# Re-pipelining the score, softmax and transpose stages one graph ahead, and moving the second layer's stored z and its W product to plain float32

A Trainium2 kernel in raw Bass, reviewed for correctness before it was run.

## The reference

~~~python
import numpy as np
import jax
import jax.numpy as jnp
def _softmax(x, axis=-1):
    return jax.nn.softmax(x, axis=axis)
def _gelu(x):
    return jax.nn.gelu(x, approximate=True)
def _silu(x):
    return jax.nn.silu(x)
def _sigmoid(x):
    return jax.nn.sigmoid(x)
def _layernorm(x, axis=-1, eps=1e-05):
    m = jnp.mean(x, axis=axis, keepdims=True)
    v = jnp.var(x, axis=axis, keepdims=True)
    return (x - m) / jnp.sqrt(v + eps)
def _scatter_add(tgt, idx, src, axis=0):
    return tgt.at[idx].add(src)
def _segment_sum(src, seg, n):
    return jax.ops.segment_sum(src, seg, n)
kernel_name = 'mk_adj_resnorm_d2_adj_r2_8cf2d1'
def setup_inputs(seed: int=0):
    np.random.seed(seed)
    _w = jnp.asarray
    def _rec_inputs():
        import jax
        import jax.numpy as jnp
        _gk = jax.random.key(seed)
        x = 7.22e-05 + 1 * jax.random.normal(jax.random.fold_in(_gk, 1), (16, 512, 256), jnp.float32)
        _a = jax.random.bernoulli(jax.random.fold_in(_gk, 2), 0.015625, (16, 512, 512))
        _a = jnp.logical_or(_a, jnp.swapaxes(_a, -1, -2))
        _a = jnp.logical_or(_a, jnp.eye(512, dtype=bool))
        adj = _a.astype(jnp.int32)
        return (x, adj)
    x, adj = _rec_inputs()
    def _L0_gnn_setup():
        import jax, jax.numpy as jnp
        import numpy as np
        ALPHA = 0.2
        NEG_INF = -1000000000.0
        key = jax.random.key(seed)
        k1, k2, k3, k4 = jax.random.split(key, 4)
        B, N, IN, OUT = (8, 1024, 256, 32)
        graph_input = jax.random.normal(k1, (B, N, IN), dtype=jnp.float32)
        adj = jax.random.randint(k2, (B, N, N), 0, 2, dtype=jnp.int32)
        W_fc = jax.random.normal(k3, (OUT, IN), dtype=jnp.float32) * (1.0 / np.sqrt(IN))
        W_attn = jax.random.normal(k4, (1, 2 * OUT), dtype=jnp.float32) * (1.0 / np.sqrt(2 * OUT))
        return {'graph_input': graph_input, 'adj': adj, 'W_fc': W_fc, 'W_attn': W_attn}
    _L0_gnn_all = _L0_gnn_setup()
    _L0_gnn_in = {k: v for k, v in _L0_gnn_all.items() if k in ('W_fc', 'W_attn')}
    del _L0_gnn_all
    def _L1_gnn_setup():
        import jax, jax.numpy as jnp
        import numpy as np
        EPS = 1e-12
        key = jax.random.key(seed)
        k1, k2 = jax.random.split(key)
        B, T, D = (8, 1024, 256)
        x = jax.random.normal(k1, (B, T, D), dtype=jnp.float32)
        adj = jax.random.randint(k2, (B, T, T), 0, 2, dtype=jnp.int32)
        return {'x': x, 'adj': adj}
    _L1_gnn_all = _L1_gnn_setup()
    _L1_gnn_in = {k: v for k, v in _L1_gnn_all.items() if k in ()}
    del _L1_gnn_all
    return {'x': x, 'adj': adj, 'L0_gnn_W_fc': _L0_gnn_in['W_fc'], 'L0_gnn_W_attn': _L0_gnn_in['W_attn']}
def reference(x, adj, L0_gnn_W_fc, L0_gnn_W_attn):
    import jax
    import jax.numpy as jnp
    def _L0_gnn_ref(graph_input, adj, W_fc, W_attn):
        import jax, jax.numpy as jnp
        import numpy as np
        ALPHA = 0.2
        NEG_INF = -1000000000.0
        h = jnp.einsum('bni,oi->bno', graph_input, W_fc)
        out_dim = W_fc.shape[0]
        a1 = W_attn[0, :out_dim]
        a2 = W_attn[0, out_dim:]
        f1 = jnp.einsum('bno,o->bn', h, a1)
        f2 = jnp.einsum('bno,o->bn', h, a2)
        scores = jax.nn.leaky_relu(f1[:, :, None] + f2[:, None, :], negative_slope=ALPHA)
        scores = jnp.where(adj == 0, NEG_INF, scores)
        attn = jax.nn.softmax(scores, axis=2)
        h_prime = jnp.einsum('bnm,bmi->bni', attn, graph_input)
        return jax.nn.elu(h_prime)
    def _L1_gnn_ref(x, adj):
        import jax, jax.numpy as jnp
        import numpy as np
        EPS = 1e-12
        a_d = adj.astype(jnp.float32)
        nrm = jnp.sqrt(jnp.maximum(jnp.sum(x * x, axis=-1, keepdims=True), EPS))
        xn = x / nrm
        a_s = jnp.einsum('btd,bsd->bts', xn, xn)
        a = jnp.einsum('bts,bsr->btr', a_s, a_d)
        out = jnp.einsum('btr,brd->btd', a, x)
        return out
    x = _layernorm(x + _L0_gnn_ref(x, adj, L0_gnn_W_fc, L0_gnn_W_attn), axis=-1)
    x = _layernorm(x + _L1_gnn_ref(x, adj), axis=-1)
    return x
_drawn_inputs = setup_inputs
def setup_inputs(seed=0):
    import zlib
    import numpy as np
    out = dict(_drawn_inputs(seed))
    spreads = {}
    factors = {}
    for name, (base, spread) in spreads.items():
        noise = np.random.default_rng([zlib.crc32(name.encode()), seed]).standard_normal(out[name].shape)
        drawn = base * np.exp(spread * noise) if base else spread * noise
        out[name] = jnp.asarray(drawn.astype(out[name].dtype))
    for name, factor in factors.items():
        out[name] = (out[name] * factor).astype(out[name].dtype)
    return out
~~~

## The kernel before

This version passed the check below.

~~~python
from contextlib import ExitStack
import numpy as np
import concourse.bass as bass
from concourse import mybir
F32 = mybir.dt.float32
F32R = mybir.dt.float32r
BF16 = mybir.dt.bfloat16
ACT = mybir.ActivationFunctionType
ALU = mybir.AluOpType
P = 128
SLOPE = 0.2
UNIT = 2.0 ** -80
LOWEST = -3e38
LN_EPS = 1e-5
NORM_EPS = 1e-12
NBUF = 3
def program(nc, x, adj, w_fc, w_attn, out):
    B, N, D = x.shape
    O = w_fc.shape[0]
    NC = N // P
    DC = D // P
    HEAD = 3
    LOOPS = (B - 2 - HEAD) // NBUF
    TAIL = HEAD + LOOPS * NBUF
    x_rows = x.rearrange("b (c p) d -> b p c d", p=P)
    adj_rows = adj.rearrange("b (c p) m -> b p c m", p=P)
    out_rows = out.rearrange("b (c p) d -> b p c d", p=P)
    with ExitStack() as ctx:
        def sb(name, shape, dt):
            return ctx.enter_context(nc.sbuf_tensor(name, shape, dt))
        def psum(name):
            return ctx.enter_context(nc.psum_tensor(name, [P, 512], F32))
        def sem(name):
            return ctx.enter_context(nc.semaphore(name))
        ident = sb("ident", [P, P], F32)
        minus_half = sb("minus_half", [P, NC], F32)
        wfc = sb("wfc", [O, D], F32)
        attn_cols = sb("attn_cols", [O, 2], F32)
        attn_wide = sb("attn_wide", [O, 2, P], F32)
        v_bcast = sb("v_bcast", [P, 2, D], F32)
        x_sb = [sb(f"x_sb{n}", [P, NC, D], F32) for n in range(NBUF)]
        x_hi = [sb(f"x_hi{n}", [P, NC, D], F32R) for n in range(NBUF)]
        x_lo = [sb(f"x_lo{n}", [P, NC, D], F32R) for n in range(NBUF)]
        adj_sb = [sb(f"adj_sb{n}", [P, NC, N], F32R) for n in range(NBUF)]
        xn = [sb(f"xn{n}", [P, NC, D], F32) for n in range(NBUF)]
        xn_hi = [sb(f"xn_hi{n}", [P, NC, D], F32R) for n in range(NBUF)]
        xn_lo = [sb(f"xn_lo{n}", [P, NC, D], F32R) for n in range(NBUF)]
        nrm = [sb(f"nrm{n}", [P, NC], F32) for n in range(NBUF)]
        f = [sb(f"f{n}", [P, 2, NC], F32) for n in range(NBUF)]
        scale2 = [sb(f"scale2_{n}", [P, NC], F32) for n in range(NBUF)]
        bias2 = [sb(f"bias2_{n}", [P, NC], F32) for n in range(NBUF)]
        y2 = [sb(f"y2_{n}", [P, NC, D], F32) for n in range(NBUF)]
        neg_max = [sb(f"neg_max{n}", [P, NC], F32) for n in range(NBUF)]
        den = [sb(f"den{n}", [P, NC], F32) for n in range(NBUF)]
        rden = [sb(f"rden{n}", [P, NC], F32) for n in range(NBUF)]
        f2_row = sb("f2_row", [P, N], F32)
        neg_base = sb("neg_base", [P, NC, N], F32)
        score_sb = sb("score_sb", [P, NC, N], F32)
        prob = sb("prob", [P, NC, N], F32)
        probT_hi = sb("probT_hi", [P, NC, N], F32R)
        probT_lo = sb("probT_lo", [P, NC, N], F32R)
        exp_h = sb("exp_h", [P, NC, D], F32)
        relu_h = sb("relu_h", [P, NC, D], F32)
        z_hi = sb("z_hi", [P, NC, D], F32R)
        z_lo = sb("z_lo", [P, NC, D], F32R)
        xnT = sb("xnT", [P, DC, N], F32)
        w_sb = sb("w_sb", [P, DC, D], F32)
        o_sb = sb("o_sb", [P, NC, D], F32)
        product = sb("product", [P, 2, NC, D], BF16)
        row_max = sb("row_max", [P, NC], F32)
        stats = sb("stats", [P, NC, 6], F32)
        mv = sb("mv", [P, NC, 2], F32)
        stats2 = sb("stats2", [P, NC, 6], F32)
        mv2 = sb("mv2", [P, NC, 2], F32)
        ve = sb("ve", [P, NC], F32)
        rstd = sb("rstd", [P, NC], F32)
        rstd_sq = sb("rstd_sq", [P, NC], F32)
        ss = sb("ss", [P, NC], F32)
        ss_floor = sb("ss_floor", [P, NC], F32)
        rnrm = sb("rnrm", [P, NC], F32)
        xn_scale = sb("xn_scale", [P, NC], F32)
        neg_mean = sb("neg_mean", [P, NC], F32)
        xn_bias = sb("xn_bias", [P, NC], F32)
        neg_mean2 = sb("neg_mean2", [P, NC], F32)
        ve2 = sb("ve2", [P, NC], F32)
        ps_f2 = psum("ps_f2")
        ps_probT = [psum(f"ps_probT{n}") for n in range(2)]
        ps_h = [psum(f"ps_h{n}") for n in range(2)]
        ps_l1 = [psum(f"ps_l1_{n}") for n in range(3)]
        Z0, XT0, W0, O0 = 0, NC, NC + DC, NC + 2 * DC
        TILES = 2 * NC + 2 * DC
        assert TILES % 3 == 0
        wfc_in = sem("wfc_in")
        x_in = [sem(f"x_in{n}") for n in range(NBUF)]
        adj_in = [sem(f"adj_in{n}") for n in range(NBUF)]
        out_stored = sem("out_stored")
        consts = sem("consts")
        attn_wide_ok = sem("attn_wide_ok")
        ps_v_ok = sem("ps_v_ok")
        v_ok = sem("v_ok")
        f_ok = sem("f_ok")
        x_hi_ok = sem("x_hi_ok")
        x_lo_ok = sem("x_lo_ok")
        f2_bcast = sem("f2_bcast")
        score_ok = sem("score_ok")
        neg_base_ok = sem("neg_base_ok")
        neg_max_ok = sem("neg_max_ok")
        f2_row_ok = sem("f2_row_ok")
        relu_z_ok = sem("relu_z_ok")
        prob_ok = sem("prob_ok")
        rden_ok = sem("rden_ok")
        probT_ps = sem("probT_ps")
        probT_hi_ok = sem("probT_hi_ok")
        probT_lo_ok = sem("probT_lo_ok")
        h_ps = sem("h_ps")
        elu_ok = sem("elu_ok")
        q_ok = sem("q_ok")
        y_ok = sem("y_ok")
        stats_ok = sem("stats_ok")
        mv_ok = sem("mv_ok")
        norm_step = sem("norm_step")
        norm_ok = sem("norm_ok")
        xn_ok = sem("xn_ok")
        xn_hi_ok = sem("xn_hi_ok")
        xn_lo_ok = sem("xn_lo_ok")
        z_ps = sem("z_ps")
        z_hi_ok = sem("z_hi_ok")
        z_lo_ok = sem("z_lo_ok")
        xnT_ps = sem("xnT_ps")
        xnT_ok = sem("xnT_ok")
        w_ps = sem("w_ps")
        w_ok = sem("w_ok")
        o_ps = sem("o_ps")
        y2_ok = sem("y2_ok")
        stats2_ok = sem("stats2_ok")
        mv2_ok = sem("mv2_ok")
        norm2_step = sem("norm2_step")
        norm2_ok = sem("norm2_ok")
        o_ok = sem("o_ok")
        block = ctx.enter_context(nc.Block())
        def run_steps(eng, step):
            for i in range(HEAD):
                step(i, i // NBUF, i % NBUF, i > 0, True)
            with eng.Fori(0, LOOPS) as j:
                for u in range(NBUF):
                    step(j * NBUF + (HEAD + u), j + (HEAD + u) // NBUF, (HEAD + u) % NBUF, True, True)
            for i in range(TAIL, B):
                step(i, i // NBUF, i % NBUF, True, i + 1 < B)
            for i in range(B, B + 2):
                step(i, i // NBUF, i % NBUF, i == B, False)
        def is_graph(i):
            return not isinstance(i, int) or 0 <= i < B
        @block.sync
        def _(sp):
            def load_x(i, n):
                sp.dma_start(x_sb[n][:], x_rows[i]).then_inc(x_in[n], 16)
            sp.dma_start(wfc[:], w_fc).then_inc(wfc_in, 16)
            for k in range(2):
                sp.dma_start(attn_cols[:, k:k + 1], w_attn[0, k * O:(k + 1) * O].rearrange("(o u) -> o u", u=1),
                             ).then_inc(wfc_in, 16)
            load_x(0, 0)
            load_x(1, 1)
            def step(i, r, n, layer1, prep):
                if (i + 2 < B) if isinstance(i, int) else True:
                    if layer1:
                        sp.wait_ge(y_ok, i)
                    load_x(i + 2, (n + 2) % NBUF)
                if is_graph(i - 2):
                    sp.wait_ge(o_ok, i - 1)
                    sp.dma_start(out_rows[i - 2], o_sb[:]).then_inc(out_stored, 16)
            run_steps(sp, step)
            sp.wait_ge(out_stored, 16 * B)
        @block.gpsimd
        def _(pool):
            def load_adj(i, n):
                pool.dma_start(adj_sb[n][:], adj_rows[i]).then_inc(adj_in[n], 16)
            load_adj(0, 0)
            load_adj(1, 1)
            pool.memset(ident[:], 0.0).then_inc(consts, 1)
            pool.memset(minus_half[:], -0.5).then_inc(consts, 1)
            pool.wait_ge(consts, 2)
            pool.affine_select(out=ident[:], in_=ident[:], compare_op=ALU.not_equal, fill=1.0, base=0,
                               pattern=[[-1, P]], channel_multiplier=1).then_inc(consts, 1)
            pool.wait_ge(consts, 3)
            def split_x(i, n):
                pool.wait_ge(x_hi_ok, i + 1)
                pool.tensor_tensor(x_lo[n][:], x_sb[n][:], x_hi[n][:].bitcast(F32),
                                   ALU.subtract).then_inc(x_lo_ok, 1)
            def split_xn(i, n):
                pool.wait_ge(xn_hi_ok, i + 1)
                pool.tensor_tensor(xn_lo[n][:], xn[n][:], xn_hi[n][:].bitcast(F32),
                                   ALU.subtract).then_inc(xn_lo_ok, 1)
            def residual(i):
                pool.wait_ge(q_ok, i + 1)
                pool.tensor_tensor(relu_h[:], relu_h[:], exp_h[:], ALU.add).then_inc(y_ok, 1)
            def norms(i, n):
                t = 8 * i
                pool.wait_ge(mv_ok, i + 1)
                pool.nop(nofuse=True)
                pool.tensor_scalar(ve[:], mv[:, :, 1], LN_EPS, 1.0, ALU.add, ALU.mult).then_inc(norm_step, 1)
                pool.tensor_scalar(neg_mean[:], mv[:, :, 0], -1.0, 1.0, ALU.mult, ALU.mult).then_inc(norm_step, 1)
                pool.wait_ge(norm_step, t + 2)
                pool.tensor_tensor(rstd[:], ve[:], minus_half[:], ALU.pow).then_inc(norm_step, 1)
                pool.wait_ge(norm_step, t + 3)
                pool.tensor_tensor(rstd_sq[:], rstd[:], rstd[:], ALU.mult).then_inc(norm_step, 1)
                pool.wait_ge(norm_step, t + 4)
                pool.tensor_tensor(ss[:], rstd_sq[:], mv[:, :, 1], ALU.mult).then_inc(norm_step, 1)
                pool.wait_ge(norm_step, t + 5)
                pool.nop(nofuse=True)
                pool.tensor_scalar(ss_floor[:], ss[:], float(D), NORM_EPS, ALU.mult, ALU.max).then_inc(norm_step, 1)
                pool.wait_ge(norm_step, t + 6)
                pool.tensor_tensor(rnrm[:], ss_floor[:], minus_half[:], ALU.pow).then_inc(norm_step, 1)
                pool.wait_ge(norm_step, t + 7)
                if is_graph(i - 1):
                    pool.wait_ge(xn_ok, i)
                pool.tensor_tensor(xn_scale[:], rstd[:], rnrm[:], ALU.mult).then_inc(norm_step, 1)
                pool.tensor_tensor(nrm[n][:], ss_floor[:], rnrm[:], ALU.mult)
                pool.wait_ge(norm_step, t + 8)
                pool.tensor_tensor(xn_bias[:], xn_scale[:], neg_mean[:], ALU.mult).then_inc(norm_ok, 1)
            def norms2(b, n):
                t = 3 * b
                pool.wait_ge(mv2_ok, b + 1)
                pool.nop(nofuse=True)
                pool.tensor_scalar(ve2[:], mv2[:, :, 1], LN_EPS, 1.0, ALU.add, ALU.mult).then_inc(norm2_step, 1)
                pool.tensor_scalar(neg_mean2[:], mv2[:, :, 0], -1.0, 1.0, ALU.mult, ALU.mult).then_inc(norm2_step, 1)
                pool.wait_ge(norm2_step, t + 2)
                pool.tensor_tensor(scale2[n][:], ve2[:], minus_half[:], ALU.pow).then_inc(norm2_step, 1)
                pool.wait_ge(norm2_step, t + 3)
                pool.tensor_tensor(bias2[n][:], scale2[n][:], neg_mean2[:], ALU.mult).then_inc(norm2_ok, 1)
            split_x(0, 0)
            def step(i, r, n, layer1, prep):
                l = (n - 1) % NBUF
                if is_graph(i - 1):
                    split_xn(i - 1, l)
                if prep:
                    split_x(i + 1, (n + 1) % NBUF)
                if is_graph(i):
                    residual(i)
                if (i + 2 < B) if isinstance(i, int) else True:
                    if layer1:
                        pool.wait_ge(z_ps, NC * i)
                    load_adj(i + 2, (n + 2) % NBUF)
                if is_graph(i):
                    norms(i, n)
                if layer1:
                    norms2(i - 1, l)
            run_steps(pool, step)
        @block.vector
        def _(dve):
            dve.wait_ge(wfc_in, 48)
            for k in range(2):
                last = nc.vector.tensor_copy(attn_wide[:, k, :], attn_cols[:, k:k + 1].to_broadcast([O, P]))
            last.then_inc(attn_wide_ok, 1)
            dve.wait_ge(ps_v_ok, 1)
            nc.vector.tensor_scalar(v_bcast[:, 0, :], ps_f2[:, 0:D], (1.0 - SLOPE) * UNIT, None,
                                    ALU.mult).then_inc(v_ok, 1)
            nc.vector.tensor_scalar(v_bcast[:, 1, :], ps_f2[:, D:2 * D], SLOPE * UNIT, None,
                                    ALU.mult).then_inc(v_ok, 1)
            dve.wait_ge(v_ok, 2)
            def node_scores(i, r, n, half):
                dve.wait_ge(x_in[n], 16 * (r + 1))
                if is_graph(i - 1):
                    dve.wait_ge(f_ok, i)
                for k in [half]:
                    for c in range(NC):
                        last = nc.vector.tensor_tensor_reduce(
                            out=product[:, k, c, :], in0=x_sb[n][:, c, :], in1=v_bcast[:, k, :], scale=1.0,
                            scalar=0.0, op0=ALU.mult, op1=ALU.add, accum_out=f[n][:, k, c:c + 1])
                if half == 1:
                    last.then_inc(f_ok, 1)
            def base(i, r, n, c):
                if c == 0:
                    dve.wait_ge(adj_in[n], 16 * (r + 1))
                    dve.wait_ge(f2_row_ok, i + 1)
                    if is_graph(i - 1):
                        dve.wait_ge(score_ok, NC * i)
                nc.vector.scalar_tensor_tensor(out=neg_base[:, c, :], in0=adj_sb[n][:, c, :].bitcast(F32), scalar=0.0,
                                               in1=f2_row[:], op0=ALU.is_equal,
                                               op1=ALU.subtract).then_inc(neg_base_ok, 1)
            def score(i, n, c):
                dve.wait_ge(relu_z_ok, NC * i + c + 1)
                dve.wait_ge(neg_base_ok, NC * i + c + 1)
                dve.nop(nofuse=True)
                nc.vector.tensor_tensor_reduce(
                    out=score_sb[:, c, :], in0=score_sb[:, c, :], in1=neg_base[:, c, :], scale=1.0, scalar=LOWEST,
                    op0=ALU.subtract, op1=ALU.max, accum_out=row_max[:, c:c + 1]).then_inc(score_ok, 1)
            def negate_max(i, n):
                dve.wait_ge(score_ok, NC * (i + 1))
                nc.vector.tensor_scalar(neg_max[n][:], row_max[:], -1.0 / UNIT, None, ALU.mult).then_inc(neg_max_ok, 1)
            def probT_lo_part(i, c):
                dve.wait_ge(probT_hi_ok, NC * i + c + 1)
                nc.vector.tensor_tensor(probT_lo[:, c, :], ps_probT[c % 2][:], probT_hi[:, c, :].bitcast(F32),
                                        ALU.subtract).then_inc(probT_lo_ok, 1)
            def residual(i, n):
                dve.wait_ge(elu_ok, NC * (i + 1))
                nc.vector.scalar_tensor_tensor(out=exp_h[:], in0=exp_h[:], scalar=1.0, in1=x_sb[n][:],
                                               op0=ALU.min, op1=ALU.add).then_inc(q_ok, 1)
            def row_stats(i, n):
                dve.wait_ge(y_ok, i + 1)
                for c in range(NC):
                    nc.vector.bn_stats(stats[:, c, :], relu_h[:, c, :]).then_inc(stats_ok, 1)
                if is_graph(i - 1):
                    dve.wait_ge(norm_ok, i)
                dve.wait_ge(stats_ok, NC * (i + 1))
                dve.nop(nofuse=True)
                for c in range(NC):
                    last = nc.vector.bn_aggr(mv[:, c, :], stats[:, c, :])
                last.then_inc(mv_ok, 1)
            def normalise(i, n):
                dve.wait_ge(norm_ok, i + 1)
                for c in range(NC):
                    last = nc.vector.tensor_scalar(xn[n][:, c, :], relu_h[:, c, :], xn_scale[:, c:c + 1],
                                                   xn_bias[:, c:c + 1], ALU.mult, ALU.add)
                last.then_inc(xn_ok, 1)
            def z_lo_part(b, n, c):
                dve.wait_ge(z_hi_ok, NC * b + c + 1)
                nc.vector.scalar_tensor_tensor(out=z_lo[:, c, :], in0=ps_l1[(Z0 + c) % 3][:, 0:D],
                                               scalar=nrm[n][:, c:c + 1], in1=z_hi[:, c, :].bitcast(F32),
                                               op0=ALU.mult, op1=ALU.subtract).then_inc(z_lo_ok, 1)
            def residual2(b, n, c):
                dve.wait_ge(o_ps, NC * b + c + 1)
                nc.vector.scalar_tensor_tensor(out=y2[n][:, c, :], in0=xn[n][:, c, :], scalar=nrm[n][:, c:c + 1],
                                               in1=ps_l1[(O0 + c) % 3][:, 0:D],
                                               op0=ALU.mult, op1=ALU.add).then_inc(y2_ok, 1)
            def row_stats2(b, n):
                for c in range(NC):
                    dve.wait_ge(y2_ok, NC * b + c + 1)
                    nc.vector.bn_stats(stats2[:, c, :], y2[n][:, c, :]).then_inc(stats2_ok, 1)
                dve.wait_ge(stats2_ok, NC * (b + 1))
                if is_graph(b - 1):
                    dve.wait_ge(norm2_ok, b)
                dve.nop(nofuse=True)
                for c in range(NC):
                    last = nc.vector.bn_aggr(mv2[:, c, :], stats2[:, c, :])
                last.then_inc(mv2_ok, 1)
            node_scores(0, 0, 0, 0)
            node_scores(0, 0, 0, 1)
            for c in range(NC):
                base(0, 0, 0, c)
            for c in range(NC):
                score(0, 0, c)
            negate_max(0, 0)
            def step(i, r, n, layer1, prep):
                m, l = (n + 1) % NBUF, (n - 1) % NBUF
                rm = r + (n + 1) // NBUF
                if is_graph(i):
                    dve.wait_ge(prob_ok, NC * (i + 1))
                    nc.vector.reciprocal(rden[n][:], den[n][:]).then_inc(rden_ok, 1)
                    probT_lo_part(i, 0)
                if prep:
                    node_scores(i + 1, rm, m, 0)
                if is_graph(i):
                    probT_lo_part(i, 1)
                if is_graph(i - 1):
                    normalise(i - 1, l)
                if is_graph(i):
                    probT_lo_part(i, 2)
                if prep:
                    node_scores(i + 1, rm, m, 1)
                if is_graph(i):
                    probT_lo_part(i, 3)
                if prep:
                    base(i + 1, rm, m, 0)
                    base(i + 1, rm, m, 1)
                if is_graph(i):
                    residual(i, n)
                if prep:
                    base(i + 1, rm, m, 2)
                    base(i + 1, rm, m, 3)
                for c in range(NC):
                    if layer1:
                        z_lo_part(i - 1, l, c)
                    if prep:
                        score(i + 1, m, c)
                if prep:
                    negate_max(i + 1, m)
                if is_graph(i):
                    row_stats(i, n)
                if layer1:
                    for c in range(NC):
                        residual2(i - 1, l, c)
                    row_stats2(i - 1, l)
            run_steps(dve, step)
        @block.scalar
        def _(act):
            def x_hi_part(i, r, n):
                act.wait_ge(x_in[n], 16 * (r + 1))
                nc.scalar.activation(x_hi[n][:], x_sb[n][:], ACT.Copy).then_inc(x_hi_ok, 1)
            def copy_f2(i):
                act.wait_ge(f2_bcast, i + 1)
                if is_graph(i - 1):
                    act.wait_ge(neg_base_ok, NC * i)
                nc.scalar.activation(f2_row[:], ps_f2[:], ACT.Copy).then_inc(f2_row_ok, 1)
            def relu_z(i, n, c):
                if c == 0:
                    act.wait_ge(f2_row_ok, i + 1)
                    if is_graph(i - 1):
                        act.wait_ge(prob_ok, NC * i)
                nc.scalar.activation(score_sb[:, c, :], f2_row[:], ACT.Relu, bias=f[n][:, 0, c:c + 1],
                                     scale=(1.0 - SLOPE) / SLOPE).then_inc(relu_z_ok, 1)
            def softmax_exp(i, n, c):
                if c == 0:
                    act.wait_ge(neg_max_ok, i + 1)
                if not isinstance(i, int) or i > 0:
                    act.wait_ge(probT_ps, NC * (i - 1) + c + 1)
                nc.scalar.activation(prob[:, c, :], score_sb[:, c, :], ACT.Exp, bias=neg_max[n][:, c:c + 1], scale=1.0 / UNIT,
                                     accum_out=den[n][:, c:c + 1]).then_inc(prob_ok, 1)
            def probT_hi_part(i, c):
                act.wait_ge(probT_ps, NC * i + c + 1)
                if not isinstance(i, int) or i > 0:
                    act.wait_ge(h_ps, NC * (i - 1) + c + 1)
                nc.scalar.activation(probT_hi[:, c, :], ps_probT[c % 2][:], ACT.Copy).then_inc(probT_hi_ok, 1)
            def elu_parts(i, n, c):
                if c == 0:
                    act.wait_ge(rden_ok, i + 1)
                    if not isinstance(i, int) or i > 0:
                        act.wait_ge(xn_ok, i)
                act.wait_ge(h_ps, NC * i + c + 1)
                nc.scalar.activation(exp_h[:, c, :], ps_h[c % 2][:, 0:D], ACT.Exp, scale=rden[n][:, c:c + 1])
                nc.scalar.activation(relu_h[:, c, :], ps_h[c % 2][:, 0:D], ACT.Relu,
                                     scale=rden[n][:, c:c + 1]).then_inc(elu_ok, 1)
            def xn_hi_part(i, n):
                act.wait_ge(xn_ok, i + 1)
                nc.scalar.activation(xn_hi[n][:], xn[n][:], ACT.Copy).then_inc(xn_hi_ok, 1)
            def z_hi_part(b, n, c):
                act.wait_ge(z_ps, NC * b + c + 1)
                if c == 0 and (not isinstance(b, int) or b > 0):
                    act.wait_ge(w_ps, DC * b)
                nc.scalar.activation(z_hi[:, c, :], ps_l1[(Z0 + c) % 3][:, 0:D], ACT.Copy,
                                     scale=nrm[n][:, c:c + 1]).then_inc(z_hi_ok, 1)
            def copy_xnT(b, d):
                act.wait_ge(xnT_ps, DC * b + d + 1)
                if d == 0 and is_graph(b - 1):
                    act.wait_ge(o_ps, NC * b)
                nc.scalar.activation(xnT[:, d, :], ps_l1[(XT0 + d) % 3][:], ACT.Copy).then_inc(xnT_ok, 1)
            def copy_w(b, d):
                act.wait_ge(w_ps, DC * b + d + 1)
                nc.scalar.activation(w_sb[:, d, :], ps_l1[(W0 + d) % 3][:, 0:D], ACT.Copy).then_inc(w_ok, 1)
            def normalise2(b, n):
                act.wait_ge(norm2_ok, b + 1)
                if is_graph(b - 1):
                    act.wait_ge(out_stored, 16 * b)
                for c in range(NC):
                    last = nc.scalar.activation(o_sb[:, c, :], y2[n][:, c, :], ACT.Identity,
                                                bias=bias2[n][:, c:c + 1], scale=scale2[n][:, c:c + 1])
                last.then_inc(o_ok, 1)
            x_hi_part(0, 0, 0)
            copy_f2(0)
            for c in range(NC):
                relu_z(0, 0, c)
            for c in range(NC):
                softmax_exp(0, 0, c)
            def step(i, r, n, layer1, prep):
                m, l = (n + 1) % NBUF, (n - 1) % NBUF
                if is_graph(i):
                    probT_hi_part(i, 0)
                if prep:
                    x_hi_part(i + 1, r + (n + 1) // NBUF, m)
                if is_graph(i):
                    probT_hi_part(i, 1)
                    probT_hi_part(i, 2)
                if is_graph(i - 1):
                    xn_hi_part(i - 1, l)
                if is_graph(i):
                    elu_parts(i, n, 0)
                    probT_hi_part(i, 3)
                    elu_parts(i, n, 1)
                    elu_parts(i, n, 2)
                    elu_parts(i, n, 3)
                if prep:
                    copy_f2(i + 1)
                for c in range(NC):
                    if prep:
                        relu_z(i + 1, m, c)
                    if layer1:
                        z_hi_part(i - 1, l, c)
                if is_graph(i - 2):
                    normalise2(i - 2, (n - 2) % NBUF)
                if layer1:
                    for d in range(DC):
                        copy_xnT(i - 1, d)
                if prep:
                    softmax_exp(i + 1, m, 0)
                    softmax_exp(i + 1, m, 1)
                if layer1:
                    copy_w(i - 1, 0)
                if prep:
                    softmax_exp(i + 1, m, 2)
                if layer1:
                    copy_w(i - 1, 1)
                if prep:
                    softmax_exp(i + 1, m, 3)
            run_steps(act, step)
        @block.tensor
        def _(pe):
            pe.wait_ge(attn_wide_ok, 1)
            for k in range(2):
                last = nc.tensor.matmul(ps_f2[:, k * D:(k + 1) * D], attn_wide[:, k, :], wfc[:], start=True, stop=True)
            last.then_inc(ps_v_ok, 1)
            def bcast_f2(i, n):
                pe.wait_ge(f_ok, i + 1)
                if isinstance(i, int) and i == 0:
                    pe.wait_ge(v_ok, 2)
                    pe.wait_ge(consts, 3)
                else:
                    pe.wait_ge(f2_row_ok, i)
                for c in range(NC):
                    last = nc.tensor.transpose(ps_f2[:, c * P:(c + 1) * P],
                                               f[n][:, 1, c:c + 1].to_broadcast([P, P]), ident[:])
                last.then_inc(f2_bcast, 1)
            def transpose_prob(i, c):
                pe.wait_ge(prob_ok, NC * i + c + 1)
                if c >= 2:
                    pe.wait_ge(probT_lo_ok, NC * i + c - 1)
                elif not isinstance(i, int) or i > 0:
                    pe.wait_ge(probT_lo_ok, NC * i + c - 1)
                for k in range(NC):
                    last = nc.tensor.transpose(ps_probT[c % 2][:, k * P:(k + 1) * P],
                                               prob[:, c, k * P:(k + 1) * P], ident[:])
                last.then_inc(probT_ps, 1)
            def attend(i, n, c):
                pe.wait_ge(probT_lo_ok, NC * i + c + 1)
                if c == 0:
                    pe.wait_ge(x_lo_ok, i + 1)
                if c >= 2 or not isinstance(i, int) or i > 0:
                    pe.wait_ge(elu_ok, NC * i + c - 1)
                for k in range(NC):
                    blk = slice(k * P, (k + 1) * P)
                    ps = ps_h[c % 2][:, 0:D]
                    nc.tensor.matmul(ps, probT_hi[:, c, blk], x_hi[n][:, k, :], start=(k == 0), stop=False)
                    nc.tensor.matmul(ps, probT_hi[:, c, blk], x_lo[n][:, k, :], start=False, stop=False)
                    last = nc.tensor.matmul(ps, probT_lo[:, c, blk], x_hi[n][:, k, :], start=False,
                                            stop=(k == NC - 1))
                last.then_inc(h_ps, 1)
            def bank_free(b, t):
                if t >= 3:
                    u = t - 3
                    g = b
                else:
                    u = TILES + t - 3
                    g = b - 1
                    if isinstance(b, int) and b == 0:
                        return
                if u < XT0:
                    pe.wait_ge(z_lo_ok, NC * g + u - Z0 + 1)
                elif u < W0:
                    pe.wait_ge(xnT_ok, DC * g + u - XT0 + 1)
                elif u < O0:
                    pe.wait_ge(w_ok, DC * g + u - W0 + 1)
                else:
                    pe.wait_ge(y2_ok, NC * g + u - O0 + 1)
            def make_z(b, n, c):
                bank_free(b, Z0 + c)
                if c == 0:
                    pe.wait_ge(xn_lo_ok, b + 1)
                ps = ps_l1[(Z0 + c) % 3][:, 0:D]
                for k in range(NC):
                    a = adj_sb[n][:, k, c * P:(c + 1) * P]
                    nc.tensor.matmul(ps, a, xn_hi[n][:, k, :], start=(k == 0), stop=False)
                    last = nc.tensor.matmul(ps, a, xn_lo[n][:, k, :], start=False, stop=(k == NC - 1))
                last.then_inc(z_ps, 1)
            def transpose_xn(b, n, d):
                bank_free(b, XT0 + d)
                for c in range(NC):
                    last = nc.tensor.transpose(ps_l1[(XT0 + d) % 3][:, c * P:(c + 1) * P],
                                               xn[n][:, c, d * P:(d + 1) * P], ident[:])
                last.then_inc(xnT_ps, 1)
            def make_w(b, n, d):
                bank_free(b, W0 + d)
                ps = ps_l1[(W0 + d) % 3][:, 0:D]
                for k in range(NC):
                    pe.wait_ge(z_lo_ok, NC * b + k + 1)
                    blk = slice(d * P, (d + 1) * P)
                    nc.tensor.matmul(ps, z_hi[:, k, blk], xn_hi[n][:, k, :], start=(k == 0), stop=False)
                    nc.tensor.matmul(ps, z_hi[:, k, blk], xn_lo[n][:, k, :], start=False, stop=False)
                    last = nc.tensor.matmul(ps, z_lo[:, k, blk], xn_hi[n][:, k, :], start=False,
                                            stop=(k == NC - 1))
                last.then_inc(w_ps, 1)
            def make_out(b, c):
                bank_free(b, O0 + c)
                ps = ps_l1[(O0 + c) % 3][:, 0:D]
                for d in range(DC):
                    if c == 0:
                        pe.wait_ge(xnT_ok, DC * b + d + 1)
                        pe.wait_ge(w_ok, DC * b + d + 1)
                    last = nc.tensor.matmul(ps, xnT[:, d, c * P:(c + 1) * P], w_sb[:, d, :], start=(d == 0),
                                            stop=(d == DC - 1))
                last.then_inc(o_ps, 1)
            bcast_f2(0, 0)
            def step(i, r, n, layer1, prep):
                m, l = (n + 1) % NBUF, (n - 1) % NBUF
                if is_graph(i):
                    transpose_prob(i, 0)
                    transpose_prob(i, 1)
                    attend(i, n, 0)
                    transpose_prob(i, 2)
                    attend(i, n, 1)
                    transpose_prob(i, 3)
                    attend(i, n, 2)
                    attend(i, n, 3)
                if prep:
                    bcast_f2(i + 1, m)
                if layer1:
                    for c in range(NC):
                        make_z(i - 1, l, c)
                    for d in range(DC):
                        transpose_xn(i - 1, l, d)
                    for d in range(DC):
                        make_w(i - 1, l, d)
                    for c in range(NC):
                        make_out(i - 1, c)
            run_steps(pe, step)
def kernel(x, adj, L0_gnn_W_fc, L0_gnn_W_attn):
    import concourse.bacc as bacc
    from concourse.bass_utils import run_bass_kernel_spmd as run
    nc = bacc.Bacc("TRN2", target_bir_lowering=False, num_devices=1)
    arrays = {"x": np.ascontiguousarray(x), "adj": np.ascontiguousarray(adj),
              "w_fc": np.ascontiguousarray(L0_gnn_W_fc), "w_attn": np.ascontiguousarray(L0_gnn_W_attn)}
    ins = [nc.dram_tensor(name, a.shape, mybir.dt.from_np(a.dtype), kind="ExternalInput").ap()
           for name, a in arrays.items()]
    out = nc.dram_tensor("out", x.shape, F32, kind="ExternalOutput").ap()
    program(nc, *ins, out)
    return run(nc, [arrays], core_ids=[0]).results[0]["out"]
~~~

## The change

The change starts more of the next graph's first-layer work inside the current step. Node scores and the f2 broadcast run two graphs ahead, while the reciprocal and the first two probability transposes run one graph ahead, and the maximum is negated per row chunk so that each exponential can start early. The split z pair becomes a single float32 `z_sb`, multiplied directly against `xn`, which drops Vector work and one semaphore. The remaining instructions on DVE, ACT and PE are reordered so that the two layers fill each other's gaps.

~~~diff
--- before.py
+++ after.py
@@ -60,10 +60,9 @@
         probT_hi = sb("probT_hi", [P, NC, N], F32R)
         probT_lo = sb("probT_lo", [P, NC, N], F32R)
         exp_h = sb("exp_h", [P, NC, D], F32)
         relu_h = sb("relu_h", [P, NC, D], F32)
-        z_hi = sb("z_hi", [P, NC, D], F32R)
-        z_lo = sb("z_lo", [P, NC, D], F32R)
+        z_sb = sb("z_sb", [P, NC, D], F32)
         xnT = sb("xnT", [P, DC, N], F32)
         w_sb = sb("w_sb", [P, DC, D], F32)
         o_sb = sb("o_sb", [P, NC, D], F32)
         product = sb("product", [P, 2, NC, D], BF16)
@@ -123,10 +122,9 @@
         xn_ok = sem("xn_ok")
         xn_hi_ok = sem("xn_hi_ok")
         xn_lo_ok = sem("xn_lo_ok")
         z_ps = sem("z_ps")
-        z_hi_ok = sem("z_hi_ok")
-        z_lo_ok = sem("z_lo_ok")
+        z_ok = sem("z_ok")
         xnT_ps = sem("xnT_ps")
         xnT_ok = sem("xnT_ok")
         w_ps = sem("w_ps")
         w_ok = sem("w_ok")
@@ -160,9 +158,9 @@
                              ).then_inc(wfc_in, 16)
             load_x(0, 0)
             load_x(1, 1)
             def step(i, r, n, layer1, prep):
-                if (i + 2 < B) if isinstance(i, int) else True:
+                if is_graph(i + 2):
                     if layer1:
                         sp.wait_ge(y_ok, i)
                     load_x(i + 2, (n + 2) % NBUF)
                 if is_graph(i - 2):
@@ -235,9 +233,9 @@
                 if prep:
                     split_x(i + 1, (n + 1) % NBUF)
                 if is_graph(i):
                     residual(i)
-                if (i + 2 < B) if isinstance(i, int) else True:
+                if is_graph(i + 2):
                     if layer1:
                         pool.wait_ge(z_ps, NC * i)
                     load_adj(i + 2, (n + 2) % NBUF)
                 if is_graph(i):
@@ -283,11 +281,15 @@
                 dve.nop(nofuse=True)
                 nc.vector.tensor_tensor_reduce(
                     out=score_sb[:, c, :], in0=score_sb[:, c, :], in1=neg_base[:, c, :], scale=1.0, scalar=LOWEST,
                     op0=ALU.subtract, op1=ALU.max, accum_out=row_max[:, c:c + 1]).then_inc(score_ok, 1)
-            def negate_max(i, n):
-                dve.wait_ge(score_ok, NC * (i + 1))
-                nc.vector.tensor_scalar(neg_max[n][:], row_max[:], -1.0 / UNIT, None, ALU.mult).then_inc(neg_max_ok, 1)
+            def negate_max(i, n, c):
+                dve.wait_ge(score_ok, NC * i + c + 1)
+                nc.vector.tensor_scalar(neg_max[n][:, c:c + 1], row_max[:, c:c + 1], -1.0 / UNIT, None,
+                                        ALU.mult).then_inc(neg_max_ok, 1)
+            def denominators(i, n):
+                dve.wait_ge(prob_ok, NC * (i + 1))
+                nc.vector.reciprocal(rden[n][:], den[n][:]).then_inc(rden_ok, 1)
             def probT_lo_part(i, c):
                 dve.wait_ge(probT_hi_ok, NC * i + c + 1)
                 nc.vector.tensor_tensor(probT_lo[:, c, :], ps_probT[c % 2][:], probT_hi[:, c, :].bitcast(F32),
                                         ALU.subtract).then_inc(probT_lo_ok, 1)
@@ -311,13 +313,8 @@
                 for c in range(NC):
                     last = nc.vector.tensor_scalar(xn[n][:, c, :], relu_h[:, c, :], xn_scale[:, c:c + 1],
                                                    xn_bias[:, c:c + 1], ALU.mult, ALU.add)
                 last.then_inc(xn_ok, 1)
-            def z_lo_part(b, n, c):
-                dve.wait_ge(z_hi_ok, NC * b + c + 1)
-                nc.vector.scalar_tensor_tensor(out=z_lo[:, c, :], in0=ps_l1[(Z0 + c) % 3][:, 0:D],
-                                               scalar=nrm[n][:, c:c + 1], in1=z_hi[:, c, :].bitcast(F32),
-                                               op0=ALU.mult, op1=ALU.subtract).then_inc(z_lo_ok, 1)
             def residual2(b, n, c):
                 dve.wait_ge(o_ps, NC * b + c + 1)
                 nc.vector.scalar_tensor_tensor(out=y2[n][:, c, :], in0=xn[n][:, c, :], scalar=nrm[n][:, c:c + 1],
                                                in1=ps_l1[(O0 + c) % 3][:, 0:D],
@@ -336,50 +333,59 @@
             node_scores(0, 0, 0, 0)
             node_scores(0, 0, 0, 1)
             for c in range(NC):
                 base(0, 0, 0, c)
-            for c in range(NC):
                 score(0, 0, c)
-            negate_max(0, 0)
+                negate_max(0, 0, c)
+            node_scores(1, 0, 1, 0)
+            node_scores(1, 0, 1, 1)
+            denominators(0, 0)
+            probT_lo_part(0, 0)
+            probT_lo_part(0, 1)
             def step(i, r, n, layer1, prep):
-                m, l = (n + 1) % NBUF, (n - 1) % NBUF
-                rm = r + (n + 1) // NBUF
-                if is_graph(i):
-                    dve.wait_ge(prob_ok, NC * (i + 1))
-                    nc.vector.reciprocal(rden[n][:], den[n][:]).then_inc(rden_ok, 1)
-                    probT_lo_part(i, 0)
-                if prep:
-                    node_scores(i + 1, rm, m, 0)
-                if is_graph(i):
-                    probT_lo_part(i, 1)
-                if is_graph(i - 1):
-                    normalise(i - 1, l)
-                if is_graph(i):
-                    probT_lo_part(i, 2)
-                if prep:
-                    node_scores(i + 1, rm, m, 1)
-                if is_graph(i):
-                    probT_lo_part(i, 3)
+                m, l, k = (n + 1) % NBUF, (n - 1) % NBUF, (n + 2) % NBUF
+                rm, rk = r + (n + 1) // NBUF, r + (n + 2) // NBUF
                 if prep:
                     base(i + 1, rm, m, 0)
                     base(i + 1, rm, m, 1)
                 if is_graph(i):
+                    probT_lo_part(i, 2)
+                if prep:
+                    base(i + 1, rm, m, 2)
+                    score(i + 1, m, 0)
+                if is_graph(i):
+                    probT_lo_part(i, 3)
+                if prep:
+                    negate_max(i + 1, m, 0)
+                    base(i + 1, rm, m, 3)
+                    score(i + 1, m, 1)
+                    negate_max(i + 1, m, 1)
+                if is_graph(i):
                     residual(i, n)
                 if prep:
-                    base(i + 1, rm, m, 2)
-                    base(i + 1, rm, m, 3)
-                for c in range(NC):
-                    if layer1:
-                        z_lo_part(i - 1, l, c)
-                    if prep:
-                        score(i + 1, m, c)
-                if prep:
-                    negate_max(i + 1, m)
+                    score(i + 1, m, 2)
+                    negate_max(i + 1, m, 2)
+                    score(i + 1, m, 3)
+                    negate_max(i + 1, m, 3)
+                if is_graph(i + 2):
+                    node_scores(i + 2, rk, k, 0)
                 if is_graph(i):
                     row_stats(i, n)
-                if layer1:
-                    for c in range(NC):
+                if is_graph(i + 2):
+                    node_scores(i + 2, rk, k, 1)
+                if prep:
+                    denominators(i + 1, m)
+                    probT_lo_part(i + 1, 0)
+                if layer1:
+                    residual2(i - 1, l, 0)
+                if prep:
+                    probT_lo_part(i + 1, 1)
+                if layer1:
+                    for c in range(1, NC):
                         residual2(i - 1, l, c)
+                if is_graph(i):
+                    normalise(i, n)
+                if layer1:
                     row_stats2(i - 1, l)
             run_steps(dve, step)
         @block.scalar
         def _(act):
@@ -398,10 +404,9 @@
                         act.wait_ge(prob_ok, NC * i)
                 nc.scalar.activation(score_sb[:, c, :], f2_row[:], ACT.Relu, bias=f[n][:, 0, c:c + 1],
                                      scale=(1.0 - SLOPE) / SLOPE).then_inc(relu_z_ok, 1)
             def softmax_exp(i, n, c):
-                if c == 0:
-                    act.wait_ge(neg_max_ok, i + 1)
+                act.wait_ge(neg_max_ok, NC * i + c + 1)
                 if not isinstance(i, int) or i > 0:
                     act.wait_ge(probT_ps, NC * (i - 1) + c + 1)
                 nc.scalar.activation(prob[:, c, :], score_sb[:, c, :], ACT.Exp, bias=neg_max[n][:, c:c + 1], scale=1.0 / UNIT,
                                      accum_out=den[n][:, c:c + 1]).then_inc(prob_ok, 1)
@@ -421,14 +426,14 @@
                                      scale=rden[n][:, c:c + 1]).then_inc(elu_ok, 1)
             def xn_hi_part(i, n):
                 act.wait_ge(xn_ok, i + 1)
                 nc.scalar.activation(xn_hi[n][:], xn[n][:], ACT.Copy).then_inc(xn_hi_ok, 1)
-            def z_hi_part(b, n, c):
+            def scale_z(b, n, c):
                 act.wait_ge(z_ps, NC * b + c + 1)
-                if c == 0 and (not isinstance(b, int) or b > 0):
+                if c == 0 and is_graph(b - 1):
                     act.wait_ge(w_ps, DC * b)
-                nc.scalar.activation(z_hi[:, c, :], ps_l1[(Z0 + c) % 3][:, 0:D], ACT.Copy,
-                                     scale=nrm[n][:, c:c + 1]).then_inc(z_hi_ok, 1)
+                nc.scalar.activation(z_sb[:, c, :], ps_l1[(Z0 + c) % 3][:, 0:D], ACT.Copy,
+                                     scale=nrm[n][:, c:c + 1]).then_inc(z_ok, 1)
             def copy_xnT(b, d):
                 act.wait_ge(xnT_ps, DC * b + d + 1)
                 if d == 0 and is_graph(b - 1):
                     act.wait_ge(o_ps, NC * b)
@@ -443,54 +448,65 @@
                 for c in range(NC):
                     last = nc.scalar.activation(o_sb[:, c, :], y2[n][:, c, :], ACT.Identity,
                                                 bias=bias2[n][:, c:c + 1], scale=scale2[n][:, c:c + 1])
                 last.then_inc(o_ok, 1)
-            x_hi_part(0, 0, 0)
             copy_f2(0)
             for c in range(NC):
                 relu_z(0, 0, c)
+            x_hi_part(0, 0, 0)
             for c in range(NC):
                 softmax_exp(0, 0, c)
+            copy_f2(1)
+            probT_hi_part(0, 0)
+            probT_hi_part(0, 1)
             def step(i, r, n, layer1, prep):
                 m, l = (n + 1) % NBUF, (n - 1) % NBUF
-                if is_graph(i):
-                    probT_hi_part(i, 0)
-                if prep:
-                    x_hi_part(i + 1, r + (n + 1) // NBUF, m)
-                if is_graph(i):
-                    probT_hi_part(i, 1)
-                    probT_hi_part(i, 2)
                 if is_graph(i - 1):
                     xn_hi_part(i - 1, l)
-                if is_graph(i):
+                if prep:
+                    relu_z(i + 1, m, 0)
+                if is_graph(i):
+                    probT_hi_part(i, 2)
                     elu_parts(i, n, 0)
+                if prep:
+                    x_hi_part(i + 1, r + (n + 1) // NBUF, m)
+                if is_graph(i):
                     probT_hi_part(i, 3)
+                if prep:
+                    relu_z(i + 1, m, 1)
+                if is_graph(i):
                     elu_parts(i, n, 1)
+                if prep:
+                    relu_z(i + 1, m, 2)
+                if is_graph(i):
                     elu_parts(i, n, 2)
                     elu_parts(i, n, 3)
                 if prep:
-                    copy_f2(i + 1)
-                for c in range(NC):
-                    if prep:
-                        relu_z(i + 1, m, c)
-                    if layer1:
-                        z_hi_part(i - 1, l, c)
+                    relu_z(i + 1, m, 3)
+                    softmax_exp(i + 1, m, 0)
+                if layer1:
+                    scale_z(i - 1, l, 0)
+                if prep:
+                    softmax_exp(i + 1, m, 1)
+                if layer1:
+                    scale_z(i - 1, l, 1)
+                    scale_z(i - 1, l, 2)
+                    scale_z(i - 1, l, 3)
+                    for d in range(DC):
+                        copy_xnT(i - 1, d)
+                if prep:
+                    softmax_exp(i + 1, m, 2)
+                    softmax_exp(i + 1, m, 3)
+                if is_graph(i + 2):
+                    copy_f2(i + 2)
+                if layer1:
+                    for d in range(DC):
+                        copy_w(i - 1, d)
+                if prep:
+                    probT_hi_part(i + 1, 0)
+                    probT_hi_part(i + 1, 1)
                 if is_graph(i - 2):
                     normalise2(i - 2, (n - 2) % NBUF)
-                if layer1:
-                    for d in range(DC):
-                        copy_xnT(i - 1, d)
-                if prep:
-                    softmax_exp(i + 1, m, 0)
-                    softmax_exp(i + 1, m, 1)
-                if layer1:
-                    copy_w(i - 1, 0)
-                if prep:
-                    softmax_exp(i + 1, m, 2)
-                if layer1:
-                    copy_w(i - 1, 1)
-                if prep:
-                    softmax_exp(i + 1, m, 3)
             run_steps(act, step)
         @block.tensor
         def _(pe):
             pe.wait_ge(attn_wide_ok, 1)
@@ -541,9 +557,9 @@
                     g = b - 1
                     if isinstance(b, int) and b == 0:
                         return
                 if u < XT0:
-                    pe.wait_ge(z_lo_ok, NC * g + u - Z0 + 1)
+                    pe.wait_ge(z_ok, NC * g + u - Z0 + 1)
                 elif u < W0:
                     pe.wait_ge(xnT_ok, DC * g + u - XT0 + 1)
                 elif u < O0:
                     pe.wait_ge(w_ok, DC * g + u - W0 + 1)
@@ -568,13 +584,11 @@
             def make_w(b, n, d):
                 bank_free(b, W0 + d)
                 ps = ps_l1[(W0 + d) % 3][:, 0:D]
                 for k in range(NC):
-                    pe.wait_ge(z_lo_ok, NC * b + k + 1)
-                    blk = slice(d * P, (d + 1) * P)
-                    nc.tensor.matmul(ps, z_hi[:, k, blk], xn_hi[n][:, k, :], start=(k == 0), stop=False)
-                    nc.tensor.matmul(ps, z_hi[:, k, blk], xn_lo[n][:, k, :], start=False, stop=False)
-                    last = nc.tensor.matmul(ps, z_lo[:, k, blk], xn_hi[n][:, k, :], start=False,
+                    if d == 0:
+                        pe.wait_ge(z_ok, NC * b + k + 1)
+                    last = nc.tensor.matmul(ps, z_sb[:, k, d * P:(d + 1) * P], xn[n][:, k, :], start=(k == 0),
                                             stop=(k == NC - 1))
                 last.then_inc(w_ps, 1)
             def make_out(b, c):
                 bank_free(b, O0 + c)
@@ -586,28 +600,33 @@
                     last = nc.tensor.matmul(ps, xnT[:, d, c * P:(c + 1) * P], w_sb[:, d, :], start=(d == 0),
                                             stop=(d == DC - 1))
                 last.then_inc(o_ps, 1)
             bcast_f2(0, 0)
+            bcast_f2(1, 1)
+            transpose_prob(0, 0)
+            transpose_prob(0, 1)
             def step(i, r, n, layer1, prep):
                 m, l = (n + 1) % NBUF, (n - 1) % NBUF
                 if is_graph(i):
-                    transpose_prob(i, 0)
-                    transpose_prob(i, 1)
                     attend(i, n, 0)
                     transpose_prob(i, 2)
                     attend(i, n, 1)
                     transpose_prob(i, 3)
                     attend(i, n, 2)
                     attend(i, n, 3)
-                if prep:
-                    bcast_f2(i + 1, m)
                 if layer1:
                     for c in range(NC):
                         make_z(i - 1, l, c)
                     for d in range(DC):
                         transpose_xn(i - 1, l, d)
                     for d in range(DC):
                         make_w(i - 1, l, d)
+                if is_graph(i + 2):
+                    bcast_f2(i + 2, (n + 2) % NBUF)
+                if prep:
+                    transpose_prob(i + 1, 0)
+                    transpose_prob(i + 1, 1)
+                if layer1:
                     for c in range(NC):
                         make_out(i - 1, c)
             run_steps(pe, step)
 def kernel(x, adj, L0_gnn_W_fc, L0_gnn_W_attn):
~~~

## The check

The check is the build for the chip, then a run in the instruction-level simulator with its race detector on. The run must end, and the outputs must be finite and agree with the reference within bounds. The ways it can end:

A. it passes
B. a data race: two accesses to the same memory (SBUF, PSUM or DRAM) that nothing orders, a PSUM bank conflict among them
C. a semaphore race: a wait that different increments can meet, or an increment or clear that is not ordered with a wait and can change what the wait sees
D. deadlock or hang: instructions wait on each other for ever, whether the build finds the cycle, the simulator stops, or the run times out
E. NaN or inf turns up in an output or on the way
F. wrong values: finite, but they differ from the reference by more than the check allows
G. a read of memory that was never written or still holds another tile's data, or an access out of bounds
H. the build refuses the kernel: no space, an operand or instruction that the hardware rules do not allow, or a check of the builder such as low-precision accumulation
I. the chip stops the program with an error

## The review, before the run

Sizes: B=16, NC=4, DC=2, LOOPS=3. Steps 0–2 are the head, 3–11 the loop, 12–15 the tail, and 16–17 the drain. In the loop `i + 2` is at most 13, so `is_graph(i + 2)` equals the old test there. In the tail it turns false at i=14.

**Deadlock (highest risk, since four engines were reordered).** Step i traced:
- DVE `base(i+1)` needs `f2_row_ok` ≥ i+2. `copy_f2(i+1)` ran in ACT step i-1, or in the prologue for graph 1.
- `probT_lo_part(i,2)` and `(i,3)` need PE `attend(i,0)`, `transpose_prob(i,2)`, `attend(i,1)` and `transpose_prob(i,3)`. These rest on `probT_lo_ok` 4i+1 and 4i+2, raised at the end of the previous DVE step.
- `softmax_exp(i+1,0)` now precedes `scale_z(i-1,0)`. It waits for `neg_max_ok` 4(i+1)+1, and nothing ahead of that on DVE needs z.
- PE `bcast_f2(i+2)` waits for `f_ok` i+3. That follows `row_stats(i)`, hence Pool `residual(i)`, which Pool issues before its `z_ps` wait.
- `make_w(i-1,1)` needs only `xnT_ok`, so PE reaches `bcast_f2` without `copy_w`, which ACT runs after `copy_f2(i+2)`.
- `make_out(i-1,3)` needs `y2_ok` 4(i-1)+1. `residual2(i-1,0)` follows `probT_lo_part(i+1,0)`, whose transpose precedes `make_out` on PE.
- `normalise(i)` needs Pool `norms(i)`, behind `z_ps` ≥ 4i. `make_z(i-1)` is earlier in PE step i.
- `node_scores(i+2)` needs `load_x(i+2)`. SP is held only by `y_ok` i and by `normalise2(i-3)` from ACT step i-1.

No cycle found. The prologue and steps 14–17 also close: `normalise(15)` is in step 15, `xn_hi_part(15)` in step 16, and `normalise2(15)` in step 17.

**Counts.** `neg_max_ok` now rises four per graph, and `act.wait_ge(neg_max_ok, NC * i + c + 1)` matches. `z_ok` rises four per graph, and both `bank_free` and `make_w` use that scale. Each compute semaphore has one incrementing engine.

**PSUM banks.**
- `ps_l1`: with TILES=12, tile t waits for the reader of t-3. z tiles now have ACT as sole reader, covered by `z_ok`. `make_z(b,0..2)` waits for `y2_ok` 4(b-1)+2..4.
- `ps_probT`: `transpose_prob(i+1,0)` waits for `probT_lo_ok` ≥ 4i+3, the last reader of bank 0.
- `ps_f2`: `bcast_f2(i+2)` waits for `f2_row_ok` i+2, so `copy_f2(i+1)` is done.
- `ps_h`: the `elu_ok` waits are unchanged.

**Single-buffered SBUF.**
- `f2_row`: `copy_f2(i+2)` waits for `neg_base_ok` 4(i+2). The `relu_z(i+1)` reads are ordered through score, `neg_max_ok` and `softmax_exp(i+1,3)`.
- `row_max`: `negate_max(i,c)` leads to exp(i,c) and `prob_ok`. `denominators(i)` waits for that before any `score(i+1)`.
- `score_sb`: `relu_z(i+1,0)` waits for `prob_ok` 4(i+1).
- `z_sb`: `scale_z(b,0)` waits for `w_ps` 2b, so both `make_w(b-1)` products have finished.
- `relu_h` and `exp_h`: `elu_parts(i+1,0)` waits for `xn_ok` i+1, which the moved `normalise(i)` raises.
- `xn_scale` and `xn_bias`: Pool waits for `xn_ok` i before overwriting them.
- `stats2` in step 16 has no `y_ok` wait. Pool `norms2(14)` precedes `split_xn(15)`, which leads through z, w and `o_ps` to `residual2(15)`.

**Triple buffers.** `xn[n]` gains a PE reader in `make_w`. Its next writer, `normalise(i)`, comes after `residual2(i-3)` waited on `o_ps`. `f[k]`, written by `node_scores(i+2)`, last served graph i-1, whose `relu_z` was waited for in `score(i-1)`. `x_sb` reuse behind `y_ok` i covers all four readers. `adj_sb` reuse behind `z_ps` 4i covers `make_z(i-1)`.

**Build and numerics.** `z_sb` and `xn` are both F32, the pairing `make_out` already uses. No old z name remains in use. SBUF falls by 4 KiB per partition. W equals the sum of nrm·(Aᵀxn)·xn as before, without the hi/lo split.

Least trusted: the same-engine reuse of `f2_row` and `row_max`, whose order is only transitive.

A 0.87, B 0.05, C 0.01, D 0.03, E 0.005, F 0.015, G 0.005, H 0.01, I 0.005.

Forecast: A.

## The result

The version passed the check.

## Why

The run passed, and the code agrees: each reordered wait traced below can be met without the instructions it holds back. No try with a line left out is shown, so each slip below is argued from the code and not run.

**The PE and ACT order around `bcast_f2`.** This is a tight place.
- On PE, `bcast_f2(i + 2, ...)` stands after `make_w` and before `make_out`.
- On ACT, `copy_f2(i + 2)` stands before `copy_w(i - 1, d)`.
- `copy_f2(i+2)` waits for the broadcast, and PE reaches it without `copy_w`. For `make_w(i-1,0)` the bank was freed by `scale_z` 3, and for `make_w(i-1,1)` by `copy_xnT` 0. Both precede `copy_f2` on ACT.

Suppose `make_out` came before `bcast_f2`. PE would stop in `make_out` on `w_ok`. ACT would stop earlier than `copy_w`, in `copy_f2`, on `f2_bcast`. That is a deadlock.

**The DVE order around `node_scores(i+2)`.** It stands before `denominators(i+1)`, `probT_lo_part(i+1,0)` and `residual2(i-1,0)`. PE's `bcast_f2(i+2)` waits for `f_ok` i+3 and precedes both `transpose_prob(i+1,0)` and `make_out`. With the second half placed after `probT_lo_part(i+1,0)`, DVE would wait for a transpose that PE issues only after the broadcast, and the broadcast would wait for that half.

**The per-chunk maximum.** `act.wait_ge(neg_max_ok, NC * i + c + 1)` matches four increments per graph. With the old wait, i+1 at c == 0 only, graph 0 would go on after `negate_max(0, 0, 0)`. The exponentials of the other chunks could then read columns of `neg_max` not yet written.

**`row_max`.** DVE reads it in `negate_max` and writes it in the next graph's `score`. The read raises `neg_max_ok`, the exponentials raise `prob_ok`, and `denominators` waits for `NC * (i + 1)` before DVE reaches the next `score`.

**`z_sb`.** `act.wait_ge(w_ps, DC * b)` holds `scale_z(b,0)` until both products of graph b-1 are done, since `w_ps` rises twice per graph. PE's waits at `d == 0` for `z_ok` up to 4b+4 also cover `d == 1`, because PE runs in order.

**`ps_l1`.** A z tile now has one reader, `scale_z`. Tiles 3 to 6 reuse the banks of z tiles 0 to 3, and `bank_free` waits for `z_ok` there. Tiles 0 to 2 of the next graph wait for `y2_ok`, the read of output tiles 1 to 3.

**`relu_h` and `exp_h`.** `normalise(i)` moved into step i. `elu_parts(i+1,0)` waits for `xn_ok` i+1, which that call raises, so the last reader has finished.

**`xn[n]`.** It has a new PE reader in `make_w`. The next writer of the slot is three graphs later, behind `residual2` of the old graph, which waited for `o_ps`. PE raises that after `make_w`.

**Ends.** `transpose_prob(15,0)` and `(15,1)` run in step 14, where `prep` is true. `bcast_f2` and `node_scores` stop after step 13. Step 16 runs the second layer of graph 15, and step 17 normalises and stores it.

**Numerics.** W is the same sum, apart from the low-by-low product that the old split left out, now from F32 `z_sb` and F32 `xn`. `make_out` already multiplied F32 by F32 in the version that passed.

**Not settled.** The error margin is not printed, so how far the values sit from the bound is unknown. One passing run shows no speed, and it does not show which waits are redundant.

## On a chip

The pass leaves speed and the chip's own rounding open. The Trainium skill's page "ScalarE: Activation LUTs" gives a measured `exp` error of up to 165 ULP for inputs in [1, 2), and nothing shown says whether the simulator's `Exp` has the same error or how much of the check's bound it would use.

## The review in hindsight

The forecast was right. One step it rested on was the placing of `bcast_f2` against `copy_w`: "`make_w(i-1,1)` needs only `xnT_ok`, so PE reaches `bcast_f2` without `copy_w`". The new ACT order could have closed a cycle there, and the review checked the bank's previous reader instead of trusting the order.

It also followed `row_max`, `f2_row` and `z_sb` across graphs, and found the wait that orders each reuse.

Two places were thin. "The prologue and steps 14–17 also close" names a few calls of the last steps, but shows no wait of the prologue, where `bcast_f2(1, 1)`, `copy_f2(1)` and `denominators(0, 0)` are new. The numerics got a single sentence without an estimate of the error.

It named the transitive order of `f2_row` and `row_max` as least trusted, though it had already closed both. The order of `node_scores`, `bcast_f2`, `copy_f2` and `copy_w` across three engines has less slack.

## What to carry to other kernels

When work is moved a graph earlier on several engines, write each engine's new order side by side, and for every wait find the instruction that raises it and what stands before that instruction on its own engine. When a per-graph increment becomes per-chunk, change every wait on it to the new count. When an operand gains a reader on another engine, or a PSUM tile loses one of its readers, find the next writer again and name the wait that orders it.
